# A change to a kernel

A Trainium2 kernel in raw Bass. Each change is traced through the code before it is run; then its result is given, and at the end why.

## The inputs

From the reference program:

~~~python
kernel_name = 'mk_adj_preln_d2_adj_r2_8d4df4'
~~~

The reference program's inputs, by name, type and shape:

~~~text
x: float32 [64, 128, 128]
adj: int32 [64, 128, 128]
nodemask: float32 [64, 128]
L0_gnn_W_fwd: float32 [128, 128]
L0_gnn_W_bwd: float32 [128, 128]
L0_gnn_W_loop: float32 [128, 128]
L0_gnn_Wg_fwd: float32 [128, 128]
L0_gnn_Wg_bwd: float32 [128, 128]
L0_gnn_Wg_loop: float32 [128, 128]
L0_gnn_b_fwd: float32 [39, 128]
L0_gnn_b_bwd: float32 [39, 128]
L0_gnn_b_loop: float32 [1, 128]
L0_gnn_bg_fwd: float32 [39, 128]
L0_gnn_bg_bwd: float32 [39, 128]
L0_gnn_bg_loop: float32 [1, 128]
L1_gnn_W_w: float32 [128, 128]
L1_gnn_W_b: float32 [128]
L1_gnn_Q_w: float32 [128, 128]
L1_gnn_Q_b: float32 [128]
L1_gnn_K_w: float32 [128, 128]
L1_gnn_K_b: float32 [128]
~~~

## The kernel

This version passes the check below. Parts that the changes do not touch are left out, as marked.

~~~python
from contextlib import ExitStack
import concourse.bass as bass
from concourse import mybir
F32 = mybir.dt.float32
BF16 = mybir.dt.bfloat16
I32 = mybir.dt.int32
ALU = mybir.AluOpType
ACT = mybir.ActivationFunctionType
AX = mybir.AxisListType
B, N, D = 64, 128, 128
PER = 4
GROUPS = B // PER
W = PER * D
RING = 4
RELS = 39
EPS = 1e-5
SLOPE = 0.2
SCALE = 1.0 / float(D) ** 0.5
MASKED = -(2.0 ** 100)
SPREAD = 32
PLAIN_SUM = 0.25 * W
CONSTANTS = 7
NAMES = (
    "stats0 rstd0 xn0 h0_turned h0T hg tanh vals onehot agg x1 stats1 rstd1 xn1 h1_turned h1T v vT hw hwS "
    "masked scores logits p p_turned pT pv rinv att y counted bn0 bn1 var_eps0 var_eps1 steep extra att_half y_half"
).split()
DMA_NAMES = ("x_in", "adj_in", "y_out")
OPEN = {"p_turned": 1, "pv": 1, "scores": 1, "p": 2, "att": 2, "pT": 1, "rinv": 1, "logits": 1, "y": 2, "y_out": 16}
def semaphores(sem, tag):
    S = {name: sem(f"{tag}_{name}") for name in NAMES}
    return S | {name: [sem(f"{tag}_{name}{r}") for r in range(RING)] for name in DMA_NAMES}
def start_counts(engine, S, *names):
    for name in names:
        for sem in S[name] if name in DMA_NAMES else [S[name]]:
            engine.sem_inc(sem, OPEN[name])
def wait(engine, S, name, value, at=None):
    if isinstance(value, int) and value <= 0:
        return
    engine.wait_ge(S[name] if at is None else S[name][at], value + OPEN.get(name, 0))
def apart(engine, j, passed):
    if not isinstance(j, int):
        engine.sem_inc(passed, 1)
def lin(j, c, per=1, plus=0):
    if isinstance(j, int):
        return per * (4 * j + c) + plus
    k = per * c + plus
    return j * (4 * per) + k if k else j * (4 * per)
def dma_round(j, c):
    r = c // RING + 1
    if isinstance(j, int):
        return 16 * (j + r)
    return j * 16 + 16 * r
def has(j, c):
    return not isinstance(j, int) or 0 <= c < GROUPS
def is_last(j, g):
    return isinstance(j, int) and g == GROUPS - 1
def ends(j, c, after):
    return isinstance(j, int) and c == GROUPS - 1 + after
def slots(engine, run, earliest, latest, first=None):
    full = -earliest
    loops = (GROUPS - latest - full) // RING
    for c in range(-latest if first is None else first, full):
        run(0, c)
    with engine.Fori(0, loops, 1) as j:
        for u in range(RING):
            run(j, full + u)
    for c in range(full + RING * loops, GROUPS - earliest):
        run(0, c)
def build(nc, t, out):
# ... lines 70 to 72 left out
    with ExitStack() as ctx:
        def sb(name, shape, dt=F32):
            return ctx.enter_context(nc.sbuf_tensor(name, shape, dt))
        def bank(name, cols=512):
            return ctx.enter_context(nc.psum_tensor(name, [128, cols], F32))
        def sem(name):
            return ctx.enter_context(nc.semaphore(name))
        pool_of_tiles = sb("pool_of_tiles", [128, 20 * W])
        tiles = iter(range(20))
        def ring(count):
            return [pool_of_tiles[:, k * W:(k + 1) * W] for k in (next(tiles) for _ in range(count))]
        x = ring(RING)
        adj = [sb(f"adj{r}", [128, W], I32) for r in range(RING)]
        x1 = ring(RING)
        y = ring(RING)
        two = range(2)
        xn0 = ring(2)
        xn1 = ring(2)
        h0T = ring(2)
        h1T = ring(2)
        th = [sb(f"th{r}", [128, W]) for r in two]
        vals = [sb(f"vals{r}", [128, W]) for r in two]
        onehot = [sb(f"onehot{r}", [128, W]) for r in two]
        masked = [sb(f"masked{r}", [128, W], BF16) for r in two]
        vT = [sb(f"vT{r}", [128, W]) for r in two]
        hW = [sb(f"hW{r}", [128, PER, D + 1]) for r in two]
        steep = sb("steep", [128, W])
        logits = [sb(f"logits{r}", [128, W]) for r in two]
# ... lines 101 to 103 left out
        rinv = [sb(f"rinv{r}", [128, PER]) for r in two]
        pT = [sb(f"pT{r}", [128, W]) for r in two]
        att = [sb(f"att{r}", [128, W]) for r in two]
        bn = [sb(f"bn{k}", [128, PER, 6]) for k in two]
        mv = [sb(f"mv{k}", [128, PER, 2]) for k in two]
        var_eps = [sb(f"var_eps{k}", [128, PER]) for k in two]
        rstd = [sb(f"rstd{k}", [128, PER]) for k in two]
        counted = sb("counted", [128, GROUPS])
        counted_out = sb("counted_out", [128, W], BF16)
        ident = sb("ident", [128, 128])
        masker = sb("masker", [128, 128], BF16)
        spread = sb("spread", [128, 128], BF16)
        unused = sb("unused", [128, PER])
        minus_half = sb("minus_half", [128, PER])
        W_loop, Wg_loop, Q_w, K_w = (sb(n, [128, 128]) for n in ("W_loop", "Wg_loop", "Q_w", "K_w"))
        W_wb = sb("W_wb", [128, D + 1])
        qk_b = sb("qk_b", [128, 2])
        WgT, QwT, KwT = (sb(n, [128, 128]) for n in ("WgT", "QwT", "KwT"))
        A = sb("A", [128, 128])
        C = sb("C", [128, 128])
# ... lines 124 to 126 left out
        w_hw = sb("w_hw", [128, D + 1])
        w_v = sb("w_v", [128, 128])
        v_bias = sb("v_bias", [128, 1])
        rows = sb("rows", [128, 3 * D + 1])
        rest = sb("rest", [128, 3 * D + 1])
        high = sb("high", [128, 3 * D + 1], BF16)
        middle = sb("middle", [128, 3 * D + 1], BF16)
        parts = sb("parts", [128, 3 * D + 1], BF16)
        over = sb("over", [128, GROUPS])
        over_row = sb("over_row", [128, 1])
        flag = sb("flag", [1, 1], I32)
# ... lines 138 to 142 left out
        extra = sb("extra", [128, B * D])
# ... lines 144 to 156 left out
        lifted = sb("lifted", [128, 2 * D])
        gvals = sb("gvals", [128, 2 * D])
        half_hot = sb("half_hot", [128, 2 * D])
        zeros = sb("zeros", [128, D], BF16)
        constants = sem("constants")
        passed = sem("passed")
        b_hg = bank("b_hg", 1024)
# ... lines 164 to 169 left out
        hg_view = b_hg[:, :].rearrange("p (b k) -> p b k", b=PER)
        def graph(tile, b):
            return tile[:, b * D:(b + 1) * D]
        def twice(row):
            return row.unsqueeze(1).to_broadcast([128, 2, row.shape[1]])
        def by_graph(tile):
            return tile[:, :].rearrange("p (b k) -> p b k", b=PER)
        def load_x(sp, S, j, c):
            r = c % RING
            wait(sp, S, "x1", lin(j, c, plus=-RING + 1))
            sp.dma_start(x[r][:, :].rearrange("p (b d) -> p b d", b=PER), x_dram[lin(j, c)]).then_inc(S["x_in"][r], 16)
        def load_adj(sp, S, j, c):
            r = c % RING
            wait(sp, S, "masked", lin(j, c, plus=-RING + 1))
            wait(sp, S, "counted", lin(j, c, plus=-RING + 1))
            sp.dma_start(adj[r][:, :].rearrange("p (b d) -> p b d", b=PER), adj_dram[lin(j, c)])\
              .then_inc(S["adj_in"][r], 16)
        def sync_store(sp, S, j, c):
            r = c % RING
            wait(sp, S, "y", lin(j, c, plus=1))
            sp.dma_start(out_dram[lin(j, c)], y[r][:, :].rearrange("p (b d) -> p b d", b=PER)).then_inc(S["y_out"][r], 16)
# ... lines 191 to 197 left out
        def sync_program(sp, S, weights=False):
# ... lines 199 to 221 left out
            for r in range(RING):
                stores = GROUPS // RING + (1 if r == (GROUPS - 1) % RING else 0)
                wait(sp, S, "y_out", 16 * stores, r)
        def mask(pool, S, j, g):
            if has(j, g):
                r = g % 2
                wait(pool, S, "scores", lin(j, g, plus=-1))
                apart(pool, j, passed)
                pool.tensor_scalar(masked[r][:, :], adj[g % RING][:, :], 0.0, None, ALU.is_equal)\
                    .then_inc(S["masked"], 1)
        def one_hot(pool, S, j, g):
            if has(j, g):
                r = g % 2
                pool.wait_ge(S["adj_in"][g % RING], dma_round(j, g))
                wait(pool, S, "agg", lin(j, g, plus=-1))
                apart(pool, j, passed)
                pool.tensor_scalar(onehot[r][:, :], adj[g % RING][:, :], 1.0, None, ALU.is_equal)\
                    .then_inc(S["onehot"], 1)
        def add_attention(pool, S, j, g):
            if has(j, g):
                r = g % RING
                wait(pool, S, "att", lin(j, g, plus=1))
                wait(pool, S, "y_out", dma_round(j, g - RING), r)
                pool.tensor_tensor(y[r][:, :], att[g % 2][:, :], x1[r][:, :], ALU.add).then_inc(S["y"], 1)
        def inverse_deviation(pool, S, j, g, k):
            if has(j, g):
                pool.wait_ge(S[f"stats{k}"], lin(j, g, plus=1))
                apart(pool, j, passed)
                pool.tensor_scalar(var_eps[k][:, :], mv[k][:, :, 1], EPS, None, ALU.add)\
                    .then_inc(S[f"var_eps{k}"], 1)
                pool.wait_ge(S[f"var_eps{k}"], lin(j, g, plus=1))
                pool.tensor_tensor(rstd[k][:, :], var_eps[k][:, :], minus_half[:, :], ALU.pow)\
                    .then_inc(S[f"rstd{k}"], 1)
        def pool_slot(pool, S, j, c):
            mask(pool, S, j, c)
            one_hot(pool, S, j, c + 1)
            inverse_deviation(pool, S, j, c + 2, 0)
            inverse_deviation(pool, S, j, c, 1)
            if not is_last(j, c - 3):
                add_attention(pool, S, j, c - 3)
        def pool_program(pool, S):
            start_counts(pool, S, "y")
            slots(pool, lambda j, c: pool_slot(pool, S, j, c), -3, 2)
        def relu_first(act, S, j, g):
            if has(j, g):
                r = g % 2
                act.wait_ge(S["h0_turned"], lin(j, g, plus=1))
                wait(act, S, "hg", lin(j, g, plus=-1))
                nc.scalar.activation(h0T[r][:, :], b_v[:, :], ACT.Relu).then_inc(S["h0T"], 1)
        def relu_second(act, S, j, g):
            if has(j, g):
                r = g % 2
                act.wait_ge(S["h1_turned"], lin(j, g, plus=1))
                wait(act, S, "scores", lin(j, g, plus=-1))
                nc.scalar.activation(h1T[r][:, :], b_h1[:, :], ACT.Relu).then_inc(S["h1T"], 1)
        def sum_bank(j, g):
            return b_v if is_last(j, g) else b_pv
        def attention(act, S, j, g):
            if has(j, g):
                r = g % 2
                wait(act, S, "pv", lin(j, g, plus=1))
                wait(act, S, "rinv", lin(j, g, plus=1))
                wait(act, S, "y", lin(j, g, plus=-1))
                for b in range(PER):
                    ins = nc.scalar.activation(graph(att[r], b), graph(sum_bank(j, g), b), ACT.Relu,
                                               scale=rinv[r][:, b:b + 1])
                    if is_last(j, g) and b % 2 == 1:
                        ins.then_inc(S["att_half"], 1)
                if not is_last(j, g):
                    ins.then_inc(S["att"], 1)
        def v_to_sbuf(act, S, j, g):
            if has(j, g):
                r = g % 2
                act.wait_ge(S["v"], lin(j, g, plus=1))
                wait(act, S, "scores", lin(j, g, plus=-1))
                nc.scalar.activation(vT[r][:, :], b_v[:, :], ACT.Identity, bias=v_bias[:, 0:1]).then_inc(S["vT"], 1)
        def count_plain(act, S, j, g):
            if has(j, g):
                act.wait_ge(S["adj_in"][g % RING], dma_round(j, g))
                wait(act, S, "counted", lin(j, g))
                col = lin(j, g)
                at = counted[:, col:col + 1] if isinstance(col, int) else counted[:, bass.ds(col, 1)]
                nc.scalar.activation(counted_out[:, :], adj[g % RING][:, :], ACT.Square, bias=minus_half[:, 0:1],
                                     accum_out=at).then_inc(S["counted"], 1)
        def hw_to_sbuf(act, S, j, g):
            if has(j, g):
                r = g % 2
                act.wait_ge(S["hw"], lin(j, g, plus=1))
                wait(act, S, "pv", lin(j, g, plus=-1))
                wait(act, S, "logits", lin(j, g, PER, -PER))
                nc.scalar.activation(hW[r][:, :, :], hg_view[:, :, 0:D + 1], ACT.Copy).then_inc(S["hwS"], 1)
        def pT_to_sbuf(act, S, j, g):
            if has(j, g):
                r = g % 2
                wait(act, S, "p_turned", lin(j, g, plus=1))
                wait(act, S, "pv", lin(j, g, plus=-1))
                nc.scalar.activation(pT[r][:, :], b_pT[:, :], ACT.Copy).then_inc(S["pT"], 1)
        def exponentials(act, S, j, g):
            if has(j, g):
                r = g % 2
                wait(act, S, "p_turned", lin(j, g, plus=-1))
                wait(act, S, "rinv", lin(j, g, plus=-1))
                for b in range(PER):
                    wait(act, S, "logits", lin(j, g, PER, b + 1))
                    ins = nc.scalar.activation(graph(p[r], b), graph(logits[r], b), ACT.Exp,
                                               bias=neg_max[r][:, b:b + 1], scale=-1.0, accum_out=p_sum[r][:, b:b + 1])
                ins.then_inc(S["p"], 1)
        def gate_tanh(act, S, j, g):
            if has(j, g):
                r = g % 2
                act.wait_ge(S["hg"], lin(j, g, plus=1))
                wait(act, S, "vals", lin(j, g, plus=-1))
                nc.scalar.activation(by_graph(th[r]), hg_view[:, :, D:2 * D], ACT.Tanh, scale=0.5).then_inc(S["tanh"], 1)
        def scalar_slot(act, S, j, c):
            if ends(j, c, 1):
                attention(act, S, j, c - 3)
                relu_second(act, S, j, c - 1)
                exponentials(act, S, j, c - 2)
                v_to_sbuf(act, S, j, c - 1)
                hw_to_sbuf(act, S, j, c - 1)
                pT_to_sbuf(act, S, j, c - 2)
                count_plain(act, S, j, c - 1)
                exponentials(act, S, j, c - 1)
                return
            if ends(j, c, 2):
                pT_to_sbuf(act, S, j, c - 2)
                attention(act, S, j, c - 3)
                return
            relu_first(act, S, j, c + 1)
            relu_second(act, S, j, c - 1)
            attention(act, S, j, c - 3)
            v_to_sbuf(act, S, j, c - 1)
            count_plain(act, S, j, c - 1)
            hw_to_sbuf(act, S, j, c - 1)
            pT_to_sbuf(act, S, j, c - 2)
            if not ends(j, c, 0):
                exponentials(act, S, j, c - 1)
            gate_tanh(act, S, j, c + 1)
        def norm_stats(dve, S, j, g, tile, k):
            for b in range(PER):
                ins = nc.vector.bn_stats(bn[k][:, b, :], graph(tile, b))
            ins.then_inc(S[f"bn{k}"], 1)
            dve.wait_ge(S[f"bn{k}"], lin(j, g, plus=1))
            apart(dve, j, passed)
            for b in range(PER):
                ins = nc.vector.bn_aggr(mv[k][:, b, :], bn[k][:, b, :])
            ins.then_inc(S[f"stats{k}"], 1)
        def norm_apply(tile_out, tile, k):
            for b in range(PER):
                ins = nc.vector.tensor_scalar(graph(tile_out, b), graph(tile, b), mv[k][:, b, 0:1],
                                              rstd[k][:, b:b + 1], ALU.subtract, ALU.mult)
            return ins
        def first_norm_stats(dve, S, j, g):
            if has(j, g):
                dve.wait_ge(S["x_in"][g % RING], dma_round(j, g))
                norm_stats(dve, S, j, g, x[g % RING], 0)
        def first_norm(dve, S, j, g):
            if has(j, g):
                dve.wait_ge(S["rstd0"], lin(j, g, plus=1))
                wait(dve, S, "h0_turned", lin(j, g, plus=-1))
                norm_apply(xn0[g % 2], x[g % RING], 0).then_inc(S["xn0"], 1)
        def second_norm(dve, S, j, g):
            if has(j, g):
                dve.wait_ge(S["rstd1"], lin(j, g, plus=1))
                wait(dve, S, "h1_turned", lin(j, g, plus=-1))
                norm_apply(xn1[g % 2], x1[g % RING], 1).then_inc(S["xn1"], 1)
        def scores_to_logits(dve, S, j, g):
            if has(j, g):
                r = g % 2
                wait(dve, S, "p", lin(j, g, plus=-1))
                dve.wait_ge(S["hwS"], lin(j, g, plus=1))
                wait(dve, S, "scores", lin(j, g, plus=1))
                for b in range(PER + 1):
                    if b < PER:
                        nc.vector.tensor_scalar(graph(steep, b), graph(b_e, b), SLOPE - 1.0, hW[r][:, b, D:D + 1],
                                                ALU.mult, ALU.max).then_inc(S["steep"], 1)
                    if b >= 1:
                        dve.wait_ge(S["steep"], lin(j, g, PER, b))
                        apart(dve, j, passed)
                        nc.vector.tensor_tensor_reduce(graph(logits[r], b - 1), graph(b_e, b - 1), graph(steep, b - 1),
                                                       -1.0, 3.0e38, ALU.add, ALU.min,
                                                       neg_max[r][:, b - 1:b]).then_inc(S["logits"], 1)
        def gated_values(dve, S, j, g):
            if has(j, g):
                r = g % 2
                dve.wait_ge(S["tanh"], lin(j, g, plus=1))
                wait(dve, S, "agg", lin(j, g, plus=-1))
                nc.vector.scalar_tensor_tensor(by_graph(vals[r]), by_graph(th[r]), 1.0, hg_view[:, :, 0:D],
                                               ALU.add, ALU.mult).then_inc(S["vals"], 1)
        def residual(dve, S, j, g, extra=None):
            if has(j, g):
                r = g % RING
                dve.wait_ge(S["agg"], lin(j, g, plus=1))
                wait(dve, S, "y", lin(j, g, plus=-RING + 1))
                if extra is None:
                    nc.vector.scalar_tensor_tensor(x1[r][:, :], b_agg[:, :], 0.0, x[r][:, :], ALU.max, ALU.add)\
                        .then_inc(S["x1"], 1)
                else:
                    at = lin(j, g, W)
                    more = extra[:, at:at + W] if isinstance(at, int) else extra[:, bass.ds(at, W)]
                    nc.vector.tensor_tensor(steep[:, :], b_agg[:, :], more, ALU.add).then_inc(S["extra"], 1)
                    dve.wait_ge(S["extra"], lin(j, g, plus=1))
                    nc.vector.scalar_tensor_tensor(x1[r][:, :], steep[:, :], 0.0, x[r][:, :], ALU.max, ALU.add)\
                        .then_inc(S["x1"], 1)
        def invert_sums(dve, S, j, g):
            if has(j, g):
                r = g % 2
                wait(dve, S, "p", lin(j, g, plus=1))
                wait(dve, S, "att", lin(j, g, plus=-1))
                nc.vector.reciprocal(rinv[r][:, :], p_sum[r][:, :]).then_inc(S["rinv"], 1)
        def second_norm_stats(dve, S, j, g):
            if has(j, g):
                r = g % RING
                dve.wait_ge(S["x1"], lin(j, g, plus=1))
                norm_stats(dve, S, j, g, x1[r], 1)
        def add_last_attention(dve, S):
            g = GROUPS - 1
            r = g % RING
            wait(dve, S, "y_out", dma_round(0, g - RING), r)
            for half in range(2):
                dve.wait_ge(S["att_half"], half + 1)
                s = slice(half * W // 2, (half + 1) * W // 2)
                nc.vector.tensor_tensor(y[r][:, s], att[g % 2][:, s], x1[r][:, s], ALU.add).then_inc(S["y_half"], 1)
        def vector_slot(dve, S, j, c, extra=None):
            if ends(j, c, 1):
                second_norm(dve, S, j, c - 1)
                scores_to_logits(dve, S, j, c - 2)
            else:
                scores_to_logits(dve, S, j, c - 2)
                second_norm(dve, S, j, c - 1)
            gated_values(dve, S, j, c)
            first_norm_stats(dve, S, j, c + 2)
            residual(dve, S, j, c, extra)
            invert_sums(dve, S, j, c - 2)
            second_norm_stats(dve, S, j, c)
            first_norm(dve, S, j, c + 2)
            if ends(j, c, 2):
                add_last_attention(dve, S)
        def turn(bank_, tile):
            for b in range(PER):
                ins = nc.tensor.transpose(graph(bank_, b), graph(tile, b), ident[:, :])
            return ins
        def keep_busy(products):
            for _ in range(products):
                nc.tensor.matmul(b_h1[:, :].rearrange("p (b k) -> p b k", b=PER), spread[:, :],
                                 spread[:, :].unsqueeze(1).to_broadcast([128, PER, 128]), start=True, stop=True)
        def gates_products(pe, S, j, g):
            if has(j, g):
                r = g % 2
                pe.wait_ge(S["h0T"], lin(j, g, plus=1))
                wait(pe, S, "hwS", lin(j, g, plus=-1))
                for b in range(PER):
                    if b % 2 == 0:
                        nc.tensor.matmul(hg_view[:, b:b + 2, :], spread[:, :], twice(parts[:, 0:2 * D]),
                                         start=True, stop=False)
                    ins = nc.tensor.matmul(hg_view[:, b, :], graph(h0T[r], b), w_hg[:, :], start=False, stop=b % 2 == 1)
                ins.then_inc(S["hg"], 1)
        def turn_first_norm(pe, S, j, g):
            if has(j, g):
                pe.wait_ge(S["xn0"], lin(j, g, plus=1))
                wait(pe, S, "vT", lin(j, g, plus=-2))
                turn(b_v, xn0[g % 2]).then_inc(S["h0_turned"], 1)
# ... lines 484 to 508 left out
        def hw_product(pe, S, j, g):
            if has(j, g):
                r = g % 2
                pe.wait_ge(S["vals"], lin(j, g, plus=2) if not isinstance(j, int) else min(g + 2, GROUPS))
                for b in range(PER):
                    if b % 2 == 0:
                        nc.tensor.matmul(hg_view[:, b:b + 2, 0:D + 1], spread[:, :], twice(parts[:, 2 * D:3 * D + 1]),
                                         start=True, stop=False)
                    ins = nc.tensor.matmul(hg_view[:, b, 0:D + 1], graph(h1T[r], b), w_hw[:, :], start=False,
                                           stop=b % 2 == 1)
                ins.then_inc(S["hw"], 1)
        def scores_product(pe, S, j, g):
            if has(j, g):
                r = g % 2
                pe.wait_ge(S["masked"], lin(j, g, plus=1))
                wait(pe, S, "logits", lin(j, g, PER))
                pe.wait_ge(S["vT"], lin(j, g, plus=1))
                nc.tensor.matmul(b_e[:, :], masker[:, :], masked[r][:, :], start=True, stop=False)
                for b in range(PER):
                    ins = nc.tensor.matmul(graph(b_e, b), graph(vT[r], b), graph(h1T[r], b), start=False,
                                           stop=b == PER - 1)
                ins.then_inc(S["scores"], 1)
# ... lines 531 to 539 left out
        def tensor_slot(pe, S, j, c):
            if ends(j, c, 1):
                turn_second_norm(pe, S, j, c - 1)
                v_product(pe, S, j, c - 1)
                hw_product(pe, S, j, c - 1)
                turn_p(pe, S, j, c - 2)
                scores_product(pe, S, j, c - 1)
                weighted_sum(pe, S, j, c - 2)
                keep_busy(6)
                return
            turn_second_norm(pe, S, j, c - 1)
            turn_p(pe, S, j, c - 2)
            if ends(j, c, 2):
                keep_busy(4)
            relational_sum(pe, S, j, c)
            v_product(pe, S, j, c - 1)
            hw_product(pe, S, j, c - 1)
            scores_product(pe, S, j, c - 1)
            gates_products(pe, S, j, c + 1)
            turn_first_norm(pe, S, j, c + 2)
            weighted_sum(pe, S, j, c - 2)
        main = semaphores(sem, "m")
# ... lines 562 to 567 left out
        scores_folded = sem("scores_folded")
        folded = sem("folded")
        flagged = sem("flagged")
# ... lines 571 to 577 left out
        def load_biases(sp):
            sp.dma_start(W_wb[:, D:D + 1], t["L1_gnn_W_b"].unsqueeze(1)).then_inc(scores_in, 16)
            sp.dma_start(qk_b[:, 0:1], t["L1_gnn_Q_b"].unsqueeze(1)).then_inc(scores_in, 16)
            sp.dma_start(qk_b[:, 1:2], t["L1_gnn_K_b"].unsqueeze(1)).then_inc(scores_in, 16)
        block = nc.Block()
        with block:
            @block.sync
            def _(sp):
                sync_program(sp, main, True)
            @block.gpsimd
            def _(pool):
                pool.memset(ident[:, :], 0.0).then_inc(constants, 1)
                pool.memset(masker[:, :], 0.0).then_inc(constants, 1)
                pool.memset(spread[:, :], 1.0 / SPREAD).then_inc(constants, 1)
                pool.memset(minus_half[:, :], -0.5).then_inc(constants, 1)
                pool.memset(parts[:, :], 0.0).then_inc(constants, 1)
                pool.wait_ge(constants, 2)
                for m, fill in ((ident, 1.0), (masker, MASKED)):
                    pool.affine_select(out=m[:, :], in_=m[:, :], compare_op=ALU.not_equal, fill=fill, base=0,
                                       pattern=[[-1, 128]], channel_multiplier=1).then_inc(constants, 1)
                pool.wait_ge(constants, CONSTANTS)
                pool_program(pool, main)
            @block.scalar
            def _(act):
# ... lines 602 to 611 left out
                nc.scalar.activation(w_hg[:, D:2 * D], b_agg[:, 0:D], ACT.Copy).then_inc(gates_folded, 1)
                start_counts(act, main, "p", "att", "pT")
                relu_first(act, main, 0, 0)
                gate_tanh(act, main, 0, 0)
                act.wait_ge(turned, 4)
                nc.scalar.activation(A[:, :], b_pv[:, 0:D], ACT.Copy)
                nc.scalar.activation(C[:, :], b_pv[:, 2 * D:3 * D], ACT.Copy)
# ... lines 619 to 627 left out
                nc.scalar.activation(w_hw[:, D:D + 1], b_pv[:, D + 1:D + 2], ACT.Copy,
                                     scale=SCALE * (1.0 - SLOPE)).then_inc(scores_folded, 1)
                gate_tanh(act, main, 0, 1)
                s = slice(3 * D, 3 * D + 1)
                act.wait_ge(scores_folded, 3)
                nc.scalar.activation(high[:, s], rows[:, s], ACT.Copy).then_inc(scores_folded, 1)
                act.wait_ge(scores_folded, 4)
                nc.scalar.activation(rest[:, s], high[:, s], ACT.Identity, bias=rows[:, s], scale=-1.0)\
                    .then_inc(scores_folded, 1)
                act.wait_ge(scores_folded, 5)
                nc.scalar.activation(middle[:, s], rest[:, s], ACT.Copy).then_inc(scores_folded, 1)
                act.wait_ge(constants, CONSTANTS)
                act.wait_ge(scores_folded, 6)
                nc.scalar.activation(parts[0:32, s], high[0:32, s], ACT.Copy)
                nc.scalar.activation(parts[32:64, s], middle[32:64, s], ACT.Copy)
                nc.scalar.activation(parts[64:96, s], middle[64:96, s], ACT.Identity, bias=rest[64:96, s],
                                     scale=-1.0).then_inc(scores_folded, 1)
                slots(act, lambda j, c: scalar_slot(act, main, j, c), -3, 1, first=1)
            @block.vector
            def _(dve):
                start_counts(dve, main, "rinv", "logits")
                first_norm_stats(dve, main, 0, 0)
                s = slice(0, 3 * D)
                dve.wait_ge(rows_in, 48)
                nc.vector.tensor_scalar(rows[:, 0:D], rows[:, 0:D], 0.5, None, ALU.mult).then_inc(folded, 1)
                dve.wait_ge(folded, 1)
                nc.vector.tensor_copy(high[:, s], rows[:, s]).then_inc(folded, 1)
                dve.wait_ge(folded, 2)
                nc.vector.tensor_tensor(rest[:, s], rows[:, s], high[:, s], ALU.subtract).then_inc(folded, 1)
                dve.wait_ge(folded, 3)
                nc.vector.tensor_copy(middle[:, s], rest[:, s]).then_inc(folded, 1)
                first_norm(dve, main, 0, 0)
                dve.wait_ge(constants, CONSTANTS)
                dve.wait_ge(folded, 4)
                nc.vector.tensor_copy(parts[0:32, s], high[0:32, s])
                nc.vector.tensor_copy(parts[32:64, s], middle[32:64, s])
                nc.vector.tensor_tensor(parts[64:96, s], rest[64:96, s], middle[64:96, s], ALU.subtract)\
                    .then_inc(folded, 1)
                first_norm_stats(dve, main, 0, 1)
                dve.wait_ge(turned, 3)
                nc.vector.tensor_copy(w_hw[:, 0:D], b_pv[:, 0:D])
                nc.vector.tensor_copy(QwT[:, :], b_pv[:, D:2 * D])
                nc.vector.tensor_copy(KwT[:, :], b_pv[:, 2 * D:3 * D]).then_inc(folded, 1)
                first_norm(dve, main, 0, 1)
                def run(j, c):
                    vector_slot(dve, main, j, c)
                    if ends(j, c, 2):
                        dve.wait_ge(main["counted"], GROUPS)
                        nc.vector.tensor_scalar(over[:, :], counted[:, :], PLAIN_SUM + 1.0, None, ALU.is_gt)\
                            .then_inc(flagged, 1)
                        dve.wait_ge(flagged, 1)
                        nc.vector.tensor_reduce(over_row[:, :], over[:, :], AX.X, ALU.max).then_inc(flagged, 1)
                slots(dve, run, -2, 2, first=0)
                dve.wait_ge(flag_turned, 1)
                nc.vector.tensor_reduce(flag[:, :], b_agg[0:1, 0:128], AX.X, ALU.max).then_inc(flagged, 1)
            @block.tensor
            def _(pe):
# ... lines 685 to 715 left out
                                 start=True, stop=True).then_inc(turned, 1)
                gates_products(pe, main, 0, 1)
                turn_first_norm(pe, main, 0, 2)
                pe.wait_ge(scores_folded, 7)
                slots(pe, lambda j, c: tensor_slot(pe, main, j, c), -2, 2, first=1)
                pe.wait_ge(flagged, 2)
                pe.wait_ge(main["x1"], GROUPS)
                nc.tensor.transpose(b_agg[0:1, 0:128], over_row[:, :], ident[:, :]).then_inc(flag_turned, 1)
        again = semaphores(sem, "a")
# ... lines 725 to 750 left out
        def relation_loads(sp, i):
            sp.dma_start(gx[:, :], t["x"][i]).then_inc(gx_in, 16)
            sp.dma_start(gadj[:, :], t["adj"][i]).then_inc(gadj_in, 16)
# ... lines 754 to 774 left out
        def scalar_again(act):
            with act.Fori(0, B, 1) as i:
                with act.Fori(0, RELS, 1) as r:
                    act.wait_ge(r_gate_in, i * RELS + r + 1)
                    nc.scalar.activation(gate[:, :], gate_in[:, :], ACT.Tanh, scale=0.5).then_inc(r_gate, 1)
            start_counts(act, again, "p", "att", "pT")
            slots(act, lambda j, c: scalar_slot(act, again, j, c), -3, 1)
        def vector_again(dve):
            nc.vector.memset(zeros[:, :], 0.0).then_inc(rel_folded, 1)
            dve.wait_ge(rel_turned, 1)
# ... lines 785 to 857 left out
            def _(sp):
                on_flag(sp, sync_again)
            @block.gpsimd
            def _(pool):
                on_flag(pool, pool_again)
            @block.scalar
            def _(act):
                on_flag(act, scalar_again)
            @block.vector
            def _(dve):
                on_flag(dve, vector_again)
            @block.tensor
            def _(pe):
                on_flag(pe, tensor_again)
_INS = ['x', 'adj', 'L0_gnn_W_fwd', 'L0_gnn_W_bwd', 'L0_gnn_W_loop', 'L0_gnn_Wg_fwd', 'L0_gnn_Wg_bwd',
        'L0_gnn_Wg_loop', 'L0_gnn_b_fwd', 'L0_gnn_b_bwd', 'L0_gnn_b_loop', 'L0_gnn_bg_fwd', 'L0_gnn_bg_bwd',
        'L0_gnn_bg_loop', 'L1_gnn_W_w', 'L1_gnn_W_b', 'L1_gnn_Q_w', 'L1_gnn_Q_b', 'L1_gnn_K_w', 'L1_gnn_K_b']
def kernel(**inputs):
# ... lines 876 to 881 left out
    for name in _INS:
        arrays[f"in_{name}"] = _np.ascontiguousarray(inputs[name])
        a = arrays[f"in_{name}"]
        aps[name] = nc.dram_tensor(f"in_{name}", a.shape, _mybir.dt.from_np(a.dtype), kind="ExternalInput").ap()
    out = nc.dram_tensor("out", (B, N, D), F32, kind="ExternalOutput").ap()
# ... lines 887 to 890 left out
~~~

## The check

Each version is built for the chip and then run in the instruction-level simulator with its race detector on. The run must end, and the outputs must be finite and agree with the reference within bounds. A version can fail by a data race, a semaphore race, a deadlock, NaN or inf, wrong values, a read of memory that it has not written, or a refusal by the build. The simulator fills memory that was never written with NaN and refuses most reads of bytes that still belong to an earlier tile. The race detector takes semaphore waits and drains, with what follows from them, as order. Queue order serves between TensorE's matmuls and transposes, except in the row-tile case below; on another engine it does not order a compute instruction's write after an earlier compute instruction's read, whatever the distance. It also counts as data races, when nothing orders them, two engines on one PSUM bank and 32-partition quadrant, reads included; two matmuls from different row tiles of one tiling mode into one bank and quadrant; and two Pool instructions in which different Q7 cores both read or both write the same 16 partitions, the cores being counted from each operand's start partition. A wait on an engine's compute instruction covers its earlier compute instructions. Most reads of SBUF or PSUM bytes last written under another tensor's name are refused, padding included.

## Change 1, to the kernel above

~~~diff
--- before.py
+++ after.py
@@ -18,11 +18,11 @@
 SCALE = 1.0 / float(D) ** 0.5
 MASKED = -(2.0 ** 100)
 SPREAD = 32
-PLAIN_SUM = 0.25 * W
-CONSTANTS = 7
+PLAIN_SUM = 1.0 * W
+CONSTANTS = 8
 NAMES = (
     "stats0 rstd0 xn0 h0_turned h0T hg tanh vals onehot agg x1 stats1 rstd1 xn1 h1_turned h1T v vT hw hwS "
-    "masked scores logits p p_turned pT pv rinv att y counted bn0 bn1 var_eps0 var_eps1 steep extra att_half y_half"
+    "masked scores logits p p_turned pT pv rinv att y bn0 bn1 neg_mean0 neg_mean1 off_one off_zero var_eps0 var_eps1 steep extra att_half y_half"
 ).split()
 DMA_NAMES = ("x_in", "adj_in", "y_out")
 OPEN = {"p_turned": 1, "pv": 1, "scores": 1, "p": 2, "att": 2, "pT": 1, "rinv": 1, "logits": 1, "y": 2, "y_out": 16}
@@ -107,14 +107,16 @@
         bn = [sb(f"bn{k}", [128, PER, 6]) for k in two]
         mv = [sb(f"mv{k}", [128, PER, 2]) for k in two]
         var_eps = [sb(f"var_eps{k}", [128, PER]) for k in two]
+        neg_mean = [sb(f"neg_mean{k}", [128, PER]) for k in two]
         rstd = [sb(f"rstd{k}", [128, PER]) for k in two]
+        squares = sb("squares", [128, 2, GROUPS])
         counted = sb("counted", [128, GROUPS])
-        counted_out = sb("counted_out", [128, W], BF16)
         ident = sb("ident", [128, 128])
         masker = sb("masker", [128, 128], BF16)
         spread = sb("spread", [128, 128], BF16)
         unused = sb("unused", [128, PER])
         minus_half = sb("minus_half", [128, PER])
+        minus_one = sb("minus_one", [128, 1])
         W_loop, Wg_loop, Q_w, K_w = (sb(n, [128, 128]) for n in ("W_loop", "Wg_loop", "Q_w", "K_w"))
         W_wb = sb("W_wb", [128, D + 1])
         qk_b = sb("qk_b", [128, 2])
@@ -128,10 +130,10 @@
         w_v = sb("w_v", [128, 128])
         v_bias = sb("v_bias", [128, 1])
         rows = sb("rows", [128, 3 * D + 1])
-        rest = sb("rest", [128, 3 * D + 1])
-        high = sb("high", [128, 3 * D + 1], BF16)
-        middle = sb("middle", [128, 3 * D + 1], BF16)
-        parts = sb("parts", [128, 3 * D + 1], BF16)
+        rest = sb("rest", [128, 2 * D])
+        high = sb("high", [128, 2 * D], BF16)
+        middle = sb("middle", [128, 2 * D], BF16)
+        parts = sb("parts", [128, 2 * D], BF16)
         over = sb("over", [128, GROUPS])
         over_row = sb("over_row", [128, 1])
         flag = sb("flag", [1, 1], I32)
@@ -157,6 +159,8 @@
         lifted = sb("lifted", [128, 2 * D])
         gvals = sb("gvals", [128, 2 * D])
         half_hot = sb("half_hot", [128, 2 * D])
+        off_one = sb("off_one", [128, W])
+        off_zero = sb("off_zero", [128, W])
         zeros = sb("zeros", [128, D], BF16)
         constants = sem("constants")
         passed = sem("passed")
@@ -181,7 +185,7 @@
         def load_adj(sp, S, j, c):
             r = c % RING
             wait(sp, S, "masked", lin(j, c, plus=-RING + 1))
-            wait(sp, S, "counted", lin(j, c, plus=-RING + 1))
+            wait(sp, S, "onehot", lin(j, c, plus=-RING + 1))
             sp.dma_start(adj[r][:, :].rearrange("p (b d) -> p b d", b=PER), adj_dram[lin(j, c)])\
               .then_inc(S["adj_in"][r], 16)
         def sync_store(sp, S, j, c):
@@ -222,43 +226,37 @@
             for r in range(RING):
                 stores = GROUPS // RING + (1 if r == (GROUPS - 1) % RING else 0)
                 wait(sp, S, "y_out", 16 * stores, r)
-        def mask(pool, S, j, g):
-            if has(j, g):
-                r = g % 2
-                wait(pool, S, "scores", lin(j, g, plus=-1))
-                apart(pool, j, passed)
-                pool.tensor_scalar(masked[r][:, :], adj[g % RING][:, :], 0.0, None, ALU.is_equal)\
-                    .then_inc(S["masked"], 1)
-        def one_hot(pool, S, j, g):
-            if has(j, g):
-                r = g % 2
-                pool.wait_ge(S["adj_in"][g % RING], dma_round(j, g))
-                wait(pool, S, "agg", lin(j, g, plus=-1))
-                apart(pool, j, passed)
-                pool.tensor_scalar(onehot[r][:, :], adj[g % RING][:, :], 1.0, None, ALU.is_equal)\
-                    .then_inc(S["onehot"], 1)
         def add_attention(pool, S, j, g):
             if has(j, g):
                 r = g % RING
                 wait(pool, S, "att", lin(j, g, plus=1))
                 wait(pool, S, "y_out", dma_round(j, g - RING), r)
                 pool.tensor_tensor(y[r][:, :], att[g % 2][:, :], x1[r][:, :], ALU.add).then_inc(S["y"], 1)
-        def inverse_deviation(pool, S, j, g, k):
-            if has(j, g):
+        def normalize(pool, S, j, g, k, tile, out):
+            if has(j, g):
+                turned_name = f"h{k}_turned"
                 pool.wait_ge(S[f"stats{k}"], lin(j, g, plus=1))
                 apart(pool, j, passed)
-                pool.tensor_scalar(var_eps[k][:, :], mv[k][:, :, 1], EPS, None, ALU.add)\
+                pool.tensor_scalar(var_eps[k][:, :], mv[k][:, :, 1], EPS, 1.0, ALU.add, ALU.mult)\
                     .then_inc(S[f"var_eps{k}"], 1)
+                pool.tensor_scalar(neg_mean[k][:, :], mv[k][:, :, 0], -1.0, 0.0, ALU.mult, ALU.add)\
+                    .then_inc(S[f"neg_mean{k}"], 1)
                 pool.wait_ge(S[f"var_eps{k}"], lin(j, g, plus=1))
                 pool.tensor_tensor(rstd[k][:, :], var_eps[k][:, :], minus_half[:, :], ALU.pow)\
                     .then_inc(S[f"rstd{k}"], 1)
+                wait(pool, S, turned_name, lin(j, g, plus=-1))
+                pool.wait_ge(S[f"neg_mean{k}"], lin(j, g, plus=1))
+                pool.wait_ge(S[f"rstd{k}"], lin(j, g, plus=1))
+                apart(pool, j, passed)
+                for b in range(PER):
+                    ins = pool.tensor_scalar(graph(out[g % 2], b), graph(tile[g % RING], b), neg_mean[k][:, b:b + 1],
+                                             rstd[k][:, b:b + 1], ALU.add, ALU.mult)
+                ins.then_inc(S[f"xn{k}"], 1)
         def pool_slot(pool, S, j, c):
-            mask(pool, S, j, c)
-            one_hot(pool, S, j, c + 1)
-            inverse_deviation(pool, S, j, c + 2, 0)
-            inverse_deviation(pool, S, j, c, 1)
+            normalize(pool, S, j, c + 2, 0, x, xn0)
             if not is_last(j, c - 3):
                 add_attention(pool, S, j, c - 3)
+            normalize(pool, S, j, c, 1, x1, xn1)
         def pool_program(pool, S):
             start_counts(pool, S, "y")
             slots(pool, lambda j, c: pool_slot(pool, S, j, c), -3, 2)
@@ -295,21 +293,34 @@
                 act.wait_ge(S["v"], lin(j, g, plus=1))
                 wait(act, S, "scores", lin(j, g, plus=-1))
                 nc.scalar.activation(vT[r][:, :], b_v[:, :], ACT.Identity, bias=v_bias[:, 0:1]).then_inc(S["vT"], 1)
-        def count_plain(act, S, j, g):
+        def sum_at(way, j, g):
+            col = lin(j, g)
+            return squares[:, way, col:col + 1] if isinstance(col, int) else squares[:, way, bass.ds(col, 1)]
+        def one_hot(act, S, j, g, exact=False):
             if has(j, g):
                 act.wait_ge(S["adj_in"][g % RING], dma_round(j, g))
-                wait(act, S, "counted", lin(j, g))
-                col = lin(j, g)
-                at = counted[:, col:col + 1] if isinstance(col, int) else counted[:, bass.ds(col, 1)]
-                nc.scalar.activation(counted_out[:, :], adj[g % RING][:, :], ACT.Square, bias=minus_half[:, 0:1],
-                                     accum_out=at).then_inc(S["counted"], 1)
-        def hw_to_sbuf(act, S, j, g):
-            if has(j, g):
-                r = g % 2
-                act.wait_ge(S["hw"], lin(j, g, plus=1))
-                wait(act, S, "pv", lin(j, g, plus=-1))
-                wait(act, S, "logits", lin(j, g, PER, -PER))
-                nc.scalar.activation(hW[r][:, :, :], hg_view[:, :, 0:D + 1], ACT.Copy).then_inc(S["hwS"], 1)
+                wait(act, S, "agg", lin(j, g, plus=-1))
+                if exact:
+                    nc.scalar.activation(off_one[:, :], adj[g % RING][:, :], ACT.Square, bias=minus_one[:, 0:1])\
+                        .then_inc(S["off_one"], 1)
+                    act.wait_ge(S["off_one"], lin(j, g, plus=1))
+                    nc.scalar.activation(onehot[g % 2][:, :], off_one[:, :], ACT.Relu, scale=-1.0, bias=1.0)\
+                        .then_inc(S["onehot"], 1)
+                else:
+                    nc.scalar.activation(onehot[g % 2][:, :], adj[g % RING][:, :], ACT.Square,
+                                         accum_out=sum_at(0, j, g)).then_inc(S["onehot"], 1)
+        def mask(act, S, j, g, exact=False):
+            if has(j, g):
+                act.wait_ge(S["adj_in"][g % RING], dma_round(j, g))
+                wait(act, S, "scores", lin(j, g, plus=-1))
+                if exact:
+                    nc.scalar.activation(off_zero[:, :], adj[g % RING][:, :], ACT.Square).then_inc(S["off_zero"], 1)
+                    act.wait_ge(S["off_zero"], lin(j, g, plus=1))
+                    nc.scalar.activation(masked[g % 2][:, :], off_zero[:, :], ACT.Relu, scale=-1.0, bias=1.0)\
+                        .then_inc(S["masked"], 1)
+                else:
+                    nc.scalar.activation(masked[g % 2][:, :], adj[g % RING][:, :], ACT.Square, bias=minus_one[:, 0:1],
+                                         accum_out=sum_at(1, j, g)).then_inc(S["masked"], 1)
         def pT_to_sbuf(act, S, j, g):
             if has(j, g):
                 r = g % 2
@@ -332,15 +343,13 @@
                 act.wait_ge(S["hg"], lin(j, g, plus=1))
                 wait(act, S, "vals", lin(j, g, plus=-1))
                 nc.scalar.activation(by_graph(th[r]), hg_view[:, :, D:2 * D], ACT.Tanh, scale=0.5).then_inc(S["tanh"], 1)
-        def scalar_slot(act, S, j, c):
+        def scalar_slot(act, S, j, c, exact=False):
             if ends(j, c, 1):
                 attention(act, S, j, c - 3)
                 relu_second(act, S, j, c - 1)
                 exponentials(act, S, j, c - 2)
                 v_to_sbuf(act, S, j, c - 1)
-                hw_to_sbuf(act, S, j, c - 1)
                 pT_to_sbuf(act, S, j, c - 2)
-                count_plain(act, S, j, c - 1)
                 exponentials(act, S, j, c - 1)
                 return
             if ends(j, c, 2):
@@ -351,13 +360,14 @@
             relu_second(act, S, j, c - 1)
             attention(act, S, j, c - 3)
             v_to_sbuf(act, S, j, c - 1)
-            count_plain(act, S, j, c - 1)
-            hw_to_sbuf(act, S, j, c - 1)
+            mask(act, S, j, c, exact)
             pT_to_sbuf(act, S, j, c - 2)
+            one_hot(act, S, j, c + 1, exact)
             if not ends(j, c, 0):
                 exponentials(act, S, j, c - 1)
             gate_tanh(act, S, j, c + 1)
         def norm_stats(dve, S, j, g, tile, k):
+            wait(dve, S, f"xn{k}", lin(j, g))
             for b in range(PER):
                 ins = nc.vector.bn_stats(bn[k][:, b, :], graph(tile, b))
             ins.then_inc(S[f"bn{k}"], 1)
@@ -366,25 +376,10 @@
             for b in range(PER):
                 ins = nc.vector.bn_aggr(mv[k][:, b, :], bn[k][:, b, :])
             ins.then_inc(S[f"stats{k}"], 1)
-        def norm_apply(tile_out, tile, k):
-            for b in range(PER):
-                ins = nc.vector.tensor_scalar(graph(tile_out, b), graph(tile, b), mv[k][:, b, 0:1],
-                                              rstd[k][:, b:b + 1], ALU.subtract, ALU.mult)
-            return ins
         def first_norm_stats(dve, S, j, g):
             if has(j, g):
                 dve.wait_ge(S["x_in"][g % RING], dma_round(j, g))
                 norm_stats(dve, S, j, g, x[g % RING], 0)
-        def first_norm(dve, S, j, g):
-            if has(j, g):
-                dve.wait_ge(S["rstd0"], lin(j, g, plus=1))
-                wait(dve, S, "h0_turned", lin(j, g, plus=-1))
-                norm_apply(xn0[g % 2], x[g % RING], 0).then_inc(S["xn0"], 1)
-        def second_norm(dve, S, j, g):
-            if has(j, g):
-                dve.wait_ge(S["rstd1"], lin(j, g, plus=1))
-                wait(dve, S, "h1_turned", lin(j, g, plus=-1))
-                norm_apply(xn1[g % 2], x1[g % RING], 1).then_inc(S["xn1"], 1)
         def scores_to_logits(dve, S, j, g):
             if has(j, g):
                 r = g % 2
@@ -401,6 +396,14 @@
                         nc.vector.tensor_tensor_reduce(graph(logits[r], b - 1), graph(b_e, b - 1), graph(steep, b - 1),
                                                        -1.0, 3.0e38, ALU.add, ALU.min,
                                                        neg_max[r][:, b - 1:b]).then_inc(S["logits"], 1)
+        def hw_to_sbuf(dve, S, j, g):
+            if has(j, g):
+                r = g % 2
+                dve.wait_ge(S["hw"], lin(j, g, plus=1))
+                wait(dve, S, "pv", lin(j, g, plus=-1))
+                nc.vector.tensor_tensor(hW[r][:, :, :], hg_view[:, :, 0:D + 1],
+                                        rows[:, 2 * D:3 * D + 1].unsqueeze(1).to_broadcast([128, PER, D + 1]), ALU.add)\
+                    .then_inc(S["hwS"], 1)
         def gated_values(dve, S, j, g):
             if has(j, g):
                 r = g % 2
@@ -443,18 +446,13 @@
                 s = slice(half * W // 2, (half + 1) * W // 2)
                 nc.vector.tensor_tensor(y[r][:, s], att[g % 2][:, s], x1[r][:, s], ALU.add).then_inc(S["y_half"], 1)
         def vector_slot(dve, S, j, c, extra=None):
-            if ends(j, c, 1):
-                second_norm(dve, S, j, c - 1)
-                scores_to_logits(dve, S, j, c - 2)
-            else:
-                scores_to_logits(dve, S, j, c - 2)
-                second_norm(dve, S, j, c - 1)
+            scores_to_logits(dve, S, j, c - 2)
             gated_values(dve, S, j, c)
             first_norm_stats(dve, S, j, c + 2)
             residual(dve, S, j, c, extra)
             invert_sums(dve, S, j, c - 2)
             second_norm_stats(dve, S, j, c)
-            first_norm(dve, S, j, c + 2)
+            hw_to_sbuf(dve, S, j, c - 1)
             if ends(j, c, 2):
                 add_last_attention(dve, S)
         def turn(bank_, tile):
@@ -511,11 +509,7 @@
                 r = g % 2
                 pe.wait_ge(S["vals"], lin(j, g, plus=2) if not isinstance(j, int) else min(g + 2, GROUPS))
                 for b in range(PER):
-                    if b % 2 == 0:
-                        nc.tensor.matmul(hg_view[:, b:b + 2, 0:D + 1], spread[:, :], twice(parts[:, 2 * D:3 * D + 1]),
-                                         start=True, stop=False)
-                    ins = nc.tensor.matmul(hg_view[:, b, 0:D + 1], graph(h1T[r], b), w_hw[:, :], start=False,
-                                           stop=b % 2 == 1)
+                    ins = nc.tensor.matmul(hg_view[:, b, 0:D + 1], graph(h1T[r], b), w_hw[:, :], start=True, stop=True)
                 ins.then_inc(S["hw"], 1)
         def scores_product(pe, S, j, g):
             if has(j, g):
@@ -591,6 +585,7 @@
                 pool.memset(spread[:, :], 1.0 / SPREAD).then_inc(constants, 1)
                 pool.memset(minus_half[:, :], -0.5).then_inc(constants, 1)
                 pool.memset(parts[:, :], 0.0).then_inc(constants, 1)
+                pool.memset(minus_one[:, :], -1.0).then_inc(constants, 1)
                 pool.wait_ge(constants, 2)
                 for m, fill in ((ident, 1.0), (masker, MASKED)):
                     pool.affine_select(out=m[:, :], in_=m[:, :], compare_op=ALU.not_equal, fill=fill, base=0,
@@ -612,6 +607,7 @@
                 nc.scalar.activation(w_hg[:, D:2 * D], b_agg[:, 0:D], ACT.Copy).then_inc(gates_folded, 1)
                 start_counts(act, main, "p", "att", "pT")
                 relu_first(act, main, 0, 0)
+                one_hot(act, main, 0, 0)
                 gate_tanh(act, main, 0, 0)
                 act.wait_ge(turned, 4)
                 nc.scalar.activation(A[:, :], b_pv[:, 0:D], ACT.Copy)
@@ -628,26 +624,15 @@
                 nc.scalar.activation(w_hw[:, D:D + 1], b_pv[:, D + 1:D + 2], ACT.Copy,
                                      scale=SCALE * (1.0 - SLOPE)).then_inc(scores_folded, 1)
                 gate_tanh(act, main, 0, 1)
-                s = slice(3 * D, 3 * D + 1)
-                act.wait_ge(scores_folded, 3)
-                nc.scalar.activation(high[:, s], rows[:, s], ACT.Copy).then_inc(scores_folded, 1)
-                act.wait_ge(scores_folded, 4)
-                nc.scalar.activation(rest[:, s], high[:, s], ACT.Identity, bias=rows[:, s], scale=-1.0)\
-                    .then_inc(scores_folded, 1)
-                act.wait_ge(scores_folded, 5)
-                nc.scalar.activation(middle[:, s], rest[:, s], ACT.Copy).then_inc(scores_folded, 1)
                 act.wait_ge(constants, CONSTANTS)
-                act.wait_ge(scores_folded, 6)
-                nc.scalar.activation(parts[0:32, s], high[0:32, s], ACT.Copy)
-                nc.scalar.activation(parts[32:64, s], middle[32:64, s], ACT.Copy)
-                nc.scalar.activation(parts[64:96, s], middle[64:96, s], ACT.Identity, bias=rest[64:96, s],
-                                     scale=-1.0).then_inc(scores_folded, 1)
+                mask(act, main, 0, 0)
+                one_hot(act, main, 0, 1)
                 slots(act, lambda j, c: scalar_slot(act, main, j, c), -3, 1, first=1)
             @block.vector
             def _(dve):
                 start_counts(dve, main, "rinv", "logits")
                 first_norm_stats(dve, main, 0, 0)
-                s = slice(0, 3 * D)
+                s = slice(0, 2 * D)
                 dve.wait_ge(rows_in, 48)
                 nc.vector.tensor_scalar(rows[:, 0:D], rows[:, 0:D], 0.5, None, ALU.mult).then_inc(folded, 1)
                 dve.wait_ge(folded, 1)
@@ -656,7 +641,6 @@
                 nc.vector.tensor_tensor(rest[:, s], rows[:, s], high[:, s], ALU.subtract).then_inc(folded, 1)
                 dve.wait_ge(folded, 3)
                 nc.vector.tensor_copy(middle[:, s], rest[:, s]).then_inc(folded, 1)
-                first_norm(dve, main, 0, 0)
                 dve.wait_ge(constants, CONSTANTS)
                 dve.wait_ge(folded, 4)
                 nc.vector.tensor_copy(parts[0:32, s], high[0:32, s])
@@ -668,14 +652,17 @@
                 nc.vector.tensor_copy(w_hw[:, 0:D], b_pv[:, 0:D])
                 nc.vector.tensor_copy(QwT[:, :], b_pv[:, D:2 * D])
                 nc.vector.tensor_copy(KwT[:, :], b_pv[:, 2 * D:3 * D]).then_inc(folded, 1)
-                first_norm(dve, main, 0, 1)
                 def run(j, c):
                     vector_slot(dve, main, j, c)
                     if ends(j, c, 2):
-                        dve.wait_ge(main["counted"], GROUPS)
+                        dve.wait_ge(main["onehot"], GROUPS)
+                        dve.wait_ge(main["masked"], GROUPS)
+                        nc.vector.tensor_tensor(counted[:, :], squares[:, 0, :], squares[:, 1, :], ALU.add)\
+                            .then_inc(flagged, 1)
+                        dve.wait_ge(flagged, 1)
                         nc.vector.tensor_scalar(over[:, :], counted[:, :], PLAIN_SUM + 1.0, None, ALU.is_gt)\
                             .then_inc(flagged, 1)
-                        dve.wait_ge(flagged, 1)
+                        dve.wait_ge(flagged, 2)
                         nc.vector.tensor_reduce(over_row[:, :], over[:, :], AX.X, ALU.max).then_inc(flagged, 1)
                 slots(dve, run, -2, 2, first=0)
                 dve.wait_ge(flag_turned, 1)
@@ -716,9 +703,9 @@
                                  start=True, stop=True).then_inc(turned, 1)
                 gates_products(pe, main, 0, 1)
                 turn_first_norm(pe, main, 0, 2)
-                pe.wait_ge(scores_folded, 7)
+                pe.wait_ge(scores_folded, 3)
                 slots(pe, lambda j, c: tensor_slot(pe, main, j, c), -2, 2, first=1)
-                pe.wait_ge(flagged, 2)
+                pe.wait_ge(flagged, 3)
                 pe.wait_ge(main["x1"], GROUPS)
                 nc.tensor.transpose(b_agg[0:1, 0:128], over_row[:, :], ident[:, :]).then_inc(flag_turned, 1)
         again = semaphores(sem, "a")
@@ -778,7 +765,7 @@
                     act.wait_ge(r_gate_in, i * RELS + r + 1)
                     nc.scalar.activation(gate[:, :], gate_in[:, :], ACT.Tanh, scale=0.5).then_inc(r_gate, 1)
             start_counts(act, again, "p", "att", "pT")
-            slots(act, lambda j, c: scalar_slot(act, again, j, c), -3, 1)
+            slots(act, lambda j, c: scalar_slot(act, again, j, c, exact=True), -3, 1)
         def vector_again(dve):
             nc.vector.memset(zeros[:, :], 0.0).then_inc(rel_folded, 1)
             dve.wait_ge(rel_turned, 1)
~~~

### Trace

1. The diff, in order.
- Constants and names: `PLAIN_SUM` becomes 512, `CONSTANTS` becomes 8. Semaphore `counted` goes; `neg_mean0/1`, `off_one`, `off_zero` arrive.
- Buffers: `neg_mean`, `squares`, `minus_one`, `off_one`, `off_zero` are added. `counted_out` goes. `rest`, `high`, `middle`, `parts` shrink to 2D columns.
- `load_adj` waits `onehot` in place of `counted`.
- Pool: mask and one-hot leave; `normalize` writes `xn0`/`xn1`.
- ACT: gains `one_hot` and `mask` with `accum_out`, loses `hw_to_sbuf` and `count_plain`.
- DVE: loses both norms, gains `hw_to_sbuf` at the end of its slot; `norm_stats` waits `xn{k}`.
- PE: `hw_product` drops the bias matmul; waits become `scores_folded` 3 and `flagged` 3.
- Preambles, the `flagged` chain and `scalar_again` follow suit.

2. Constants. Six memsets and two `affine_select` make 8. `minus_one` is first read in `mask(act, main, 0, 0)`, after `act.wait_ge(constants, CONSTANTS)`. Net growth of SBUF is about 2 KB.

3. Values. For adj 0 or 1, adj² is the one-hot, (adj−1)² is the zero mask, and together they sum to 512 per row and group. One entry of 2 gives 516 > 513, so the flag is raised. `squares` columns: one-hot 0 and 1 in the preamble, 2 to 15 from slots 1 to 14; mask 0 in the preamble, 1 to 15 from slots 1 to 15. DVE waits for 16 of each. All are written.

4. Pool `normalize`. Can `neg_mean(g+1)` overwrite while `xn(g)` still reads it on the same engine? Pool first waits `stats{k}` for g+1, and DVE's `norm_stats` for g+1 first did `wait(dve, S, f"xn{k}", lin(j, g))`, which needs `xn(g)`. The same chain protects `mv`, `bn`, `var_eps` and `rstd`. Reads of fresh `var_eps`, `neg_mean` and `rstd` each have their own wait.

5. Tiles that Pool now reads. `load_x(g+4)` waits x1(g), which follows agg, vals, tanh, hg, h0T, h0_turned and so xn0(g). `residual(g+4)` waits y(g), which Pool issues after xn1(g). Both hold.

6. Start-up. DVE's `first_norm_stats(0,1)` waits xn0 ≥ 1. Pool at c=−2 needs only stats0 ≥ 1 and the constants, so it proceeds. At c=0 Pool wants stats0 ≥ 3, which DVE slot 0 gives after `gated_values(0)`. In a middle slot c, PE's `gates_products(c+1)` needs hwS(c−1) from the end of DVE slot c, whose own needs (among them agg(c), p(c−2), xn1(c−1)) come earlier. No cycle shows.

7. The exact path on ACT. Is `off_one` rewritten before the Relu read it? `mask(g)` waits on its own `off_zero` between `one_hot(g)` and `one_hot(g+1)`, and a wait covers earlier instructions. `off_zero` is covered likewise by the `off_one` wait.

8. The bias. `hw_to_sbuf` on DVE takes one PSUM input and one SBUF input, which the Trainium skill's PSUM page allows (at most one tensor input from PSUM). For `rows[:, 3D]`, the old ACT code read it after `scores_folded` 3, and PE waits for 3 before any `hw_product`, so hw ≥ 1 carries that order.

9. `hW[r]` overwrite on DVE. The `logits` wait was removed with the move. pv(g−2) follows p(g−2), which follows all four logits(g−2), so the earlier DVE reads of `hW` are done.

10. PSUM `b_hg`, middle trip c=6. PE runs `hw_product(5)` after vals ≥ 7; DVE reads it in `hw_to_sbuf(5)`; PE's `gates_products(7)` waits hwS ≥ 6, that is hwS(5), and then slot 7 runs `hw_product(6)`. The order between one hw read and the next hw write therefore comes through `gates_products`.

11. Last trips. At c=15, `gates_products(16)` fails `has` (16 < GROUPS is false), so it issues neither the matmul nor the wait. What then orders DVE's read for group 14 before `hw_product(15)`, in PE slot 16, overwrites the same columns?
- `hw_product(15)` waits `min(g + 2, GROUPS)` = 16 on vals. vals(15) comes from `gated_values(15)` in DVE slot 15.
- DVE slot 15 runs scores_to_logits(13), gated_values(15), residual(15), invert_sums(13), second_norm_stats(15), then `hw_to_sbuf(dve, S, j, c - 1)` for group 14. vals(15) precedes the read and does not cover it.

12. Other routes into PE before `hw_product(15)`. xn1(15) comes from Pool, which waits stats1(15), again ahead of `hw_to_sbuf(14)` on DVE. h1T(15) comes from ACT slot 16, after `attention(13)`, whose rinv(13) is also ahead of it. `exponentials(14)`, which needs logits(14) and so follows hwS(14), stands after `relu_second(15)`; in slot 15 the guard `if not ends(j, c, 0)` skips it. In PE slot 16, `turn_p(14)` and `scores_product(15)`, which depend on logits(14), come after `hw_product(15)`. PE slot 15's `scores_product(14)` needs only logits(13).

13. How the old code closed this: `hw_to_sbuf(14)` was on ACT in slot 15, and `relu_second(15)` followed on ACT in slot 16, so h1T(15) covered the read. The move to DVE removes that. Parts of `turn_second_norm`, `v_product` and `weighted_sum` are left out; their unseen waits are not guessed at, and nothing printed supplies hwS(14).

14. So DVE reading both `b_hg` banks for group 14 and TensorE writing the same banks and quadrants for group 15 are unordered. The Trainium skill's PSUM page names a TensorE write beside a VectorE read on one bank and quadrant as a collision; here the bytes are the same too. The event counts do not depend on the input.

15. The `flagged` chain. Increments are now 1, 2, 3 and the final flag reduce 4. PE waits 3, the `over_row` reduce, correctly. Any wait inside `on_flag` is left out and not judged.

16. Weighing. Start-up, ring reuse, fast mask values and `hW` reuse all close. The tail reuse of `b_hg` between groups 14 and 15 has no ordering wait in the printed code. A detector that works from waits would report it whatever the timing, so the forecast is a data race in the last slots of the main pass.

Verdict before the run: it fails with a data race (chance of passing: 13 in 100).

### Result

The version failed with a data race.

~~~text
PsumBankConflict: PSUM bank conflict (core 0): PE WRITE(b_hg) and the earlier DVE READ(b_hg) both use PSUM bank 0, partitions 0-31, and nothing orders them: the earlier instruction is DVE instruction #495 and engine PE is only synchronized with DVE instructions through #494.
Prior Instruction I-1447 : DVE TensorTensor wait:S[m_pv]>=14 out=[dt.float32@hW0_set:[[516, 128], [1, 516]]] in=[dt.float32@b_hg_set:[[1024, 128], [256, 4], [1, 129]], dt.float32@rows_set+256:[[385, 128], [0, 4], [1, 129]]] op=AluOpType.add  update:S[m_hwS]++1
Current Instruction I-1974 :  PE Matmult wait:S[m_vals]>=16 out=[dt.float32@b_hg_set:[[1024, 128], [1, 129]]] in=[dt.float32@w_hw_set:[[129, 128], [1, 129]], dt.float32@pool_of_tiles_set+9728:[[10240, 128], [1, 128]]] start_tensor_calc=True stop_tensor_calc=True tile_size=(128, 128) tile_position=(0, 0) 
~~~

## Trying a fix

Steps 11 to 14 found this fault. DVE #495 is `hw_to_sbuf` for group 14, reading `b_hg` into `hW0`; PE's `vals` >= 16 write is `hw_product(15)`, and PE knows DVE only through #494. PE must wait for `hwS` >= 15, the read itself.

~~~diff
--- before.py
+++ after.py
@@ -509,4 +509,5 @@
                 r = g % 2
                 pe.wait_ge(S["vals"], lin(j, g, plus=2) if not isinstance(j, int) else min(g + 2, GROUPS))
+                wait(pe, S, "hwS", lin(j, g))
                 for b in range(PER):
                     ins = nc.tensor.matmul(hg_view[:, b, 0:D + 1], graph(h1T[r], b), w_hw[:, :], start=True, stop=True)
~~~

`hw_product(15)` now waits for `hwS` >= 15, the increment of the very read named. In earlier slots the count repeats what `gates_products` already awaited. No cycle shows: DVE slot 15 needs hw(14), tanh(15) and agg(15) among others, all issued without PE slot 16. DVE alone raises `hwS`, so its increments are ordered. The remaining risk is a second race hidden in left-out tail waits, once covered by ACT order; the printed chains close. Chance of passing: 83 in 100.

The patched version passed the check.

The pass confirms the cause and that start-up and tail still run in the simulator; the patched version was not run on a chip. It cures the fault: the product waits for the completed read. For groups 1 to 14 the wait repeats one that `gates_products` made; for group 15 it gives up only the unsafe overlap. That the second pass calls `hw_product` too is inferred, since the lines of `tensor_again` are left out.

## Why change 1 failed

The rule that decides is the checker's: two engines may not use one PSUM bank and 32-partition quadrant without order between them. Before the change ACT made the read of `b_hg`, and its own later work fed the next product, so the tail needed no wait of its own.

A chip has the hazard too. The PSUM page of the Trainium skill says a TensorE write beside a VectorE read on one bank and quadrant is not arbitrated, raises `PSUM_COLLISION` and can return wrong data. Here the bytes are also reused. Whether the two overlap in real timing is not run.

The trace in hindsight. The forecast before the run was right. Step 11 decided it: `gates_products(16)` gives no wait, and "vals(15) precedes the read and does not cover it". Step 12 closed the printed detours. Steps 8 and 13 rested partly on left-out lines: the first `scores_folded` increments, and the PE waits in `turn_second_norm` and `v_product`. The message settles step 13's doubt, since it finds no other order. The pass of the patched version settles, for the checker, start-up in step 6 and the `flagged` chain of the main pass in step 15. It bears on the exact path in step 7 only if the drawn `adj` raises the flag, which nothing printed shows, since the inputs' values and the `on_flag` lines are left out.

To carry over. When a PSUM read moves to another engine, list for the last groups which wait orders it before the next write of that bank and quadrant by another engine, because a wait inside a `has`-guarded neighbour can vanish at the tail and a clamped count such as `min(g + 2, GROUPS)` adds nothing once an earlier wait has asked for the same count.
